# A change to a kernel

A Trainium2 kernel in raw Bass. Each change is traced through the code before it is run; then its result is given, and at the end why.

## The inputs

From the reference program:

~~~python
kernel_name = 'mk_xattn_seq_d2_seqx_r8_2ecdf2'
~~~

The reference program's inputs, by name, type and shape:

~~~text
x: float32 [64, 128, 128]
ctx_1024: float32 [64, 77, 128]
mask_Bx1xSxS2_ff0: float32 [64, 1, 128, 77]
mask_1x1xSxS2_ff0: float32 [1, 1, 128, 77]
mask_1xSxS2_bk1: bool [1, 128, 77]
L0_xattn_ln1_w: float32 [128]
L0_xattn_ln2_w: float32 [128]
L0_xattn_Wq: float32 [128, 1024]
L0_xattn_Wk: float32 [128, 256]
L0_xattn_Wv: float32 [128, 256]
L0_xattn_Wo: float32 [1024, 128]
L0_xattn_Wgate: float32 [128, 512]
L0_xattn_Wup: float32 [128, 512]
L0_xattn_Wdown: float32 [512, 128]
L1_xattn_position_encoding: float32 [1, 512, 128]
L1_xattn_content_bias: float32 [16, 64]
L1_xattn_position_bias: float32 [16, 64]
L1_xattn_segment_encoding: float32 [2, 16, 64]
L1_xattn_segment_bias: float32 [16, 64]
L1_xattn_Wq: float32 [128, 16, 64]
L1_xattn_Wk: float32 [128, 16, 64]
L1_xattn_Wv: float32 [128, 16, 64]
L1_xattn_Wr: float32 [128, 16, 64]
L1_xattn_Wo: float32 [128, 16, 64]
L1_xattn_ln1_gamma: float32 [128]
L1_xattn_ln1_beta: float32 [128]
L1_xattn_W1: float32 [128, 512]
L1_xattn_b1: float32 [512]
L1_xattn_W2: float32 [512, 128]
L1_xattn_b2: float32 [128]
L1_xattn_ln2_gamma: float32 [128]
L1_xattn_ln2_beta: float32 [128]
~~~

## The kernel

This version passes the check below. Parts that the changes do not touch are left out, as marked.

~~~python
from contextlib import ExitStack
import concourse.bass as bass
from concourse import mybir
F32 = mybir.dt.float32
U8 = mybir.dt.uint8
ALU = mybir.AluOpType
ACT = mybir.ActivationFunctionType
AX = mybir.AxisListType
B, S, C, H = 64, 128, 77, 128
NH, D = 16, 64
CC = NH // 2
GKV = 4
FF = 512
FC = FF // 128
J = S + C - 1
CW1 = C + 1
BANKS = [(0, 6), (6, 11), (11, 16)]
# ... lines 18 to 21 left out
EPS0, EPS1 = 1e-6, 1e-12
def at_least(eng, sem, value):
    if isinstance(value, int) and value <= 0:
        return
    eng.wait_ge(sem, value)
def upto_last(count):
    return min(count, B) if isinstance(count, int) else count
# ... lines 29 to 33 left out
        sp.nop(nofuse=True)
def by_pairs(eng, first, end, step):
    with eng.Fori(first // 2, end // 2) as half:
        for k in range(2):
            step(2 * half + (first % 2 + k), (first + k) % 2)
def active(b):
    return not isinstance(b, int) or 0 <= b < B
def steady_and_last(eng, step):
    for t in range(3):
        step(t, t % 2)
    by_pairs(eng, 3, B - 3, step)
    for t in range(B - 3, B + 2):
        step(t, t % 2)
def bcast_mid(ap, n):
    return ap.unsqueeze(1).to_broadcast([ap.shape[0], n, ap.shape[1]])
def bcast_last(ap, n):
    return ap.unsqueeze(2).to_broadcast([ap.shape[0], ap.shape[1], n])
def layer0(nc, d, x1T, ident, ps, halfneg):
    with ExitStack() as ctx:
        def sb(name, shape, dt=F32):
            return ctx.enter_context(nc.sbuf_tensor("l0_" + name, shape, dt))
# ... lines 55 to 58 left out
        wo = sb("wo", [128, CC, H])
# ... lines 60 to 64 left out
        XC = [sb(f"XC{p}", [128, 2, H]) for p in range(2)]
        XT = [sb(f"XT{p}", [128, S]) for p in range(2)]
        CT = [sb(f"CT{p}", [128, C]) for p in range(2)]
# ... lines 68 to 72 left out
        rstd = [sb(f"rstd{p}", [128, 2]) for p in range(2)]
# ... lines 74 to 76 left out
        VA = [sb(f"VA{p}", [C, GKV, D]) for p in range(2)]
# ... lines 78 to 82 left out
        P = sb("P", [128, NH, C])
        MX = sb("MX", [128, NH])
        PT = sb("PT", [C, NH, S])
        RS = sb("RS", [128, NH])
        AT = sb("AT", [128, CC, S])
# ... lines 88 to 96 left out
        HT = sb("HT", [128, FC, S])
# ... lines 98 to 107 left out
        s_ready, s_masked, s_max, s_centred, p_ready = (sem(n) for n in ("s_ready", "s_masked", "s_max", "s_centred", "p_ready"))
        pt_ready, pt_out = sem("pt_ready"), sem("pt_out")
        sum_ready, sum_inv, p_normed = sem("sum_ready"), sem("sum_inv"), sem("p_normed")
        pv_ready, at_out, wo_ready, xp_ready = sem("pv_ready"), sem("at_out"), sem("wo_ready"), sem("xp_ready")
# ... lines 112 to 117 left out
        def _(sp):
            def load(b, p):
                dma_after(sp, squared, b - 1)
                dma_after(sp, q_ready, 2 * (b - 1))
                dma_after(sp, kv_ready, b - 1)
                sp.dma_start(XC[p][:, 0, :], d["x"][b, :, :]).then_inc(x_in[p], 16)
                sp.dma_start(XC[p][0:C, 1, :], d["ctx"][b, :, :]).then_inc(x_in[p], 16)
                sp.dma_start(XT[p][:, :], d["xT"][b, :, :]).then_inc(x_in[p], 16)
                sp.dma_start(CT[p][:, :], d["ctxT"][:, b, :]).then_inc(x_in[p], 16)
# ... lines 127 to 154 left out
        def _(pe):
# ... lines 156 to 172 left out
            def weigh_values(m, p, k):
                pe.wait_ge(pt_out, 4 * m + 2 + 2 * k)
                for u in range(2):
                    g = 2 * k + u
                    mm = nc.tensor.matmul(ps[64 * u:64 * u + 64, 6 + k, :], VA[p][:, g, :],
                                          PT[:, 4 * g:4 * g + 4, :].rearrange("c n q -> c (n q)"), start=True, stop=True)
                mm.then_inc(pv_ready, 1)
# ... lines 180 to 191 left out
            def scores(f):
# ... lines 193 to 201 left out
            def project_out(m):
                pe.wait_ge(at_out, 2 * (m + 1))
                at_least(pe, hnt_out, m)
                for c in range(CC):
                    mm = nc.tensor.matmul(ps[:, 5, 0:H], AT[:, c, :], wo[:, c, :], start=(c == 0), stop=(c == CC - 1))
                mm.then_inc(wo_ready, 1)
            def transpose_normed(e):
                pe.wait_ge(hn_ready, e + 1)
                nc.tensor.transpose(ps[:, 5, 0:S], HN[:, :], ident[:, :]).then_inc(hnt_ready, 1)
# ... lines 211 to 217 left out
            def up(e):
                for k in range(FC):
                    mm = nc.tensor.matmul(ps[:, 4, k * S:(k + 1) * S], wgu[:, FF + k * 128:FF + (k + 1) * 128], HNT[:, :],
                                          start=True, stop=True)
                mm.then_inc(up_ready, 1)
            def down(e, p):
                pe.wait_ge(ht_ready, e + 1)
                for k in range(FC):
                    nc.tensor.matmul(ps[:, 3, 0:S], wd[:, k, :], HT[:, k, :], start=(k == 0), stop=False)
                nc.tensor.matmul(ps[:, 3, 0:S], XP[p][:, :], ident[:, :], start=False, stop=True).then_inc(down_ready, 1)
# ... lines 228 to 261 left out
        def _(act):
            def probs_evict(m):
                at_least(act, pv_ready, 2 * m)
                for g, bank in enumerate((6, 7, 0, 1)):
                    act.wait_ge(pt_ready, 4 * m + g + 1)
                    nc.scalar.copy(PT[:, 4 * g:4 * g + 4, :], ps[0:C, bank, :].rearrange("c (n q) -> c n q", n=4)).then_inc(pt_out, 1)
            def attn_evict(m):
                at_least(act, wo_ready, m)
                for k in range(2):
                    act.wait_ge(pv_ready, 2 * m + k + 1)
                    nc.scalar.copy(AT[:, 4 * k:4 * k + 4, :], ps[:, 6 + k, :].rearrange("c (n q) -> c n q", n=4)).then_inc(at_out, 1)
# ... lines 273 to 282 left out
            def normed_evict(e):
                act.wait_ge(hnt_ready, e + 1)
                at_least(act, up_ready, e)
                nc.scalar.copy(HNT[:, :], ps[:, 5, 0:S]).then_inc(hnt_out, 1)
# ... lines 287 to 290 left out
            def exps(f, k):
                act.wait_ge(s_centred, 2 * f + k + 1)
                nc.scalar.activation(P[:, 8 * k:8 * k + 8, :], P[:, 8 * k:8 * k + 8, :], ACT.Exp).then_inc(p_ready, 1)
# ... lines 294 to 333 left out
        def _(dve):
# ... lines 335 to 347 left out
            def normalise(f):
# ... lines 349 to 410 left out
            for p in range(2):
                last = nc.vector.memset(XC[p][:, :, :], 0.0)
# ... lines 413 to 423 left out
            nc.vector.tensor_scalar(wd[:, :, :], wd[:, :, :], 0.5, None, ALU.mult).then_inc(w_scaled, 1)
            steady_and_last(dve, step)
        @block.gpsimd
        def _(pool):
            def centre(f):
                for k in range(2):
                    pool.wait_ge(s_max, 2 * f + k + 1)
                    nc.gpsimd.tensor_tensor(P[:, 8 * k:8 * k + 8, :], P[:, 8 * k:8 * k + 8, :],
                                            bcast_last(MX[:, 8 * k:8 * k + 8], C), ALU.subtract).then_inc(s_centred, 1)
            def rope_cos(f):
                pool.wait_ge(q_out, 2 * (f + 1))
                at_least(pool, qt_ready, 2 * f)
                nc.gpsimd.tensor_tensor(QA[:, :, :], QE[:, :].rearrange("p (n d) -> p n d", d=D), bcast_mid(rope_q[:, 0:D], NH),
                                        ALU.mult).then_inc(q_cos, 1)
            def rope_sum(f):
                pool.wait_ge(q_cos, f + 1)
                pool.wait_ge(q_sin, f + 1)
                nc.gpsimd.tensor_tensor(QA[:, :, :], QA[:, :, :], QB[:, :, :], ALU.add).then_inc(q_roped, 1)
            def rope_keys(f):
# ... lines 443 to 451 left out
                nc.gpsimd.tensor_tensor(kb[:, :, h:], k[:, :, 0:h], bcast_mid(rope_k[:, D + h:], GKV), ALU.mult).then_inc(k_parts, 1)
                pool.wait_ge(k_parts, f + 1)
                nc.gpsimd.tensor_tensor(KA[:, :], KA[:, :], KB[:, :], ALU.add).then_inc(k_roped, 1)
            def rstd_x(f, p):
# ... lines 456 to 458 left out
                nc.gpsimd.tensor_tensor(rstd[p][:, :], ms[:, :], halfneg[:, 0:2], ALU.pow).then_inc(rstd_ready, 1)
# ... lines 460 to 480 left out
def prepare1(nc, d, t, ident, ones, ps):
    MT, GM, WT, U, DW, DC, ctxT = t["MT"], t["GM"], t["WT"], t["U"], t["DW"], t["DC"], t["ctxT"]
    with ExitStack() as ctx:
        def sb(name, shape, dt=F32):
            return ctx.enter_context(nc.sbuf_tensor("pr_" + name, shape, dt))
# ... lines 486 to 511 left out
        def _(pe):
# ... lines 513 to 527 left out
            pe.wait_ge(r_out, 2 * CC)
# ... lines 529 to 574 left out
        def _(dve):
            dve.wait_ge(w_in, 96)
            nc.vector.memset(U[:, :, :], 0.0).then_inc(dse_out, 0 + 1)
            nc.vector.tensor_tensor(dse[:, :], se1, se0, ALU.subtract).then_inc(small_out, 1)
            dve.wait_ge(small_out, 1)
            nc.vector.tensor_tensor(pr[:, 0, :], sbias, se0, ALU.mult)
            nc.vector.tensor_tensor(pr[:, 1, :], sbias, dse[:, :], ALU.mult).then_inc(small_out, 1)
            for c in range(CC):
                dve.wait_ge(r_ready, c + 1)
                nc.vector.tensor_scalar(rS[:, c, :], ps[:, c, 0:J], se0[:, c:c + 1], None, ALU.add).then_inc(rs_out, 1)
                nc.vector.tensor_copy(rT[:, c, :], ps[:, c, 0:J]).then_inc(r_out, 1)
            for c in range(CC):
                dve.wait_ge(r_out, c + 1)
                nc.vector.tensor_scalar(rT[:, c, :], rT[:, c, :], pb[:, c:c + 1], None, ALU.mult).then_inc(r_out, 1)
            s = 0
            for table in (GM, WT):
                for n in range(NH):
                    dve.wait_ge(step_ready, s + 1)
                    nc.vector.tensor_scalar(table[:, n, :], ps[:, s % 8, 0:J], SCALE, None, ALU.mult).then_inc(step_out, 1)
                    s += 1
            for g in range(4):
                dve.wait_ge(step_ready, s + 1)
                first = 8 * (g // 2) + g % 2
                nc.vector.tensor_scalar(MT[:, first:first + 7:2, :], ps[:, s % 8, :].rearrange("p (n h) -> p n h", n=4), SCALE, None,
                                        ALU.mult).then_inc(step_out, 1)
                s += 1
            for table in (cw, DW):
                for u in range(2):
                    dve.wait_ge(step_ready, s + 1)
                    nc.vector.tensor_scalar(table[:, u:NH:2], ps[:, s % 8, 0:CC], SCALE, None, ALU.mult).then_inc(step_out, 1)
                    s += 1
            for u in range(2):
                dve.wait_ge(step_ready, s + 1)
                nc.vector.tensor_scalar(bc[:, u:NH:2], ps[:, s % 8, 0:CC], SCALE, None, ALU.mult)
                nc.vector.tensor_scalar(DC[:, u:NH:2], ps[:, s % 8, CC:2 * CC], SCALE, None, ALU.mult).then_inc(step_out, 1)
                s += 1
            dve.wait_ge(step_out, s)
            nc.vector.tensor_tensor(WT[:, :, :], WT[:, :, :], bcast_last(bc[:, :], J), ALU.add).then_inc(consts, 1)
# ... lines 613 to 619 left out
def position_terms(nc, t, bd, x1T, ps):
    GM, WT, U = t["GM"], t["WT"], t["U"]
    with ExitStack() as ctx:
        def sb(name, shape, dt=F32):
            return ctx.enter_context(nc.sbuf_tensor("pt_" + name, shape, dt))
# ... lines 625 to 629 left out
        stored = [sem(f"stored{p}") for p in range(2)]
        block = ctx.enter_context(nc.Block())
        def loop(eng, step):
            step(0, 0)
            step(1, 1)
            by_pairs(eng, 2, S // 2, step)
        @block.scalar
        def _(act):
            def step(k, p):
                at_least(act, g_ready, 3 * (k - 1))
                nc.scalar.copy(xq[p][:, :, :], x1T[:, :, bass.ds(2 * k, 2)].rearrange("p b s -> p s b")).then_inc(xq_ready, 1)
            loop(act, step)
        @block.tensor
        def _(pe):
            def step(k, p):
                pe.wait_ge(xq_ready, k + 1)
                at_least(pe, w_added, 3 * (k - 1))
                for g, (a, z) in enumerate(BANKS):
                    nc.tensor.matmul(ps[:, 3 * p + g, 0:(z - a) * CW1], xq[p][:, :, :].rearrange("p s b -> p (s b)"),
                                     GM[:, a:z, bass.ds(S - 2 - 2 * k, CW1)], start=True, stop=True).then_inc(g_ready, 1)
            loop(pe, step)
        @block.vector
        def _(dve):
            def step(k, p):
                at_least(dve, stored[p], 16 * (k - p))
                for g, (a, z) in enumerate(BANKS):
                    dve.wait_ge(g_ready, 3 * k + g + 1)
                    nc.vector.tensor_tensor(ev[p][:, a:z, :], ps[:, 3 * p + g, 0:(z - a) * CW1].rearrange("p (n c) -> p n c", c=CW1),
                                            WT[:, a:z, bass.ds(S - 2 - 2 * k, CW1)], ALU.add).then_inc(w_added, 1)
            loop(dve, step)
        @block.gpsimd
        def _(pool):
            def step(k, p):
                pool.wait_ge(w_added, 3 * k + 3)
                nc.gpsimd.tensor_tensor(ev[p][:, :, :], ev[p][:, :, :], U[:, :, :], ALU.add).then_inc(u_added, 1)
            loop(pool, step)
        @block.sync
        def _(sp):
            def step(k, p):
                dma_after(sp, u_added, k + 1)
                for s in range(2):
                    sp.dma_start(bd[:, 2 * k + s, :], ev[p][64 * s:64 * s + 64, :, :].rearrange("b n c -> b (n c)")).then_inc(stored[p], 16)
            loop(sp, step)
            for p in range(2):
                sp.wait_ge(stored[p], 32 * (S // 4))
def layer1(nc, d, t, bd, out, x1T, ident, ps, halfneg):
    MT, DW, DC, ctxT = t["MT"], t["DW"], t["DC"], t["ctxT"]
    with ExitStack() as ctx:
        def sb(name, shape, dt=F32):
            return ctx.enter_context(nc.sbuf_tensor("l1_" + name, shape, dt))
        def sem(name):
            return ctx.enter_context(nc.semaphore("l1_" + name))
        wv = sb("wv", [128, NH * D])
        wo = sb("wo", [128, CC, H])
        w1 = sb("w1", [128, FF])
        w2 = sb("w2", [128, FC, H])
        b1 = sb("b1", [128, FC])
        rows = sb("rows", [128, 5, H])
        seg8 = sb("seg8", [128, C], U8)
        seg = sb("seg", [128, C])
        nm = sb("nm", [128, C])
        XT = [sb(f"XT{p}", [128, S]) for p in range(2)]
        CT = [sb(f"CT{p}", [128, C]) for p in range(2)]
        BD = [sb(f"BD{p}", [128, NH, CW1]) for p in range(2)]
        DS = sb("DS", [128, NH])
        T = sb("T", [128, NH, C])
        Z = sb("Z", [128, NH, 2, C])
        X1 = [sb(f"X1{p}", [128, H]) for p in range(2)]
        VA = [sb(f"VA{p}", [C, NH, D]) for p in range(2)]
        P = sb("P", [128, NH, C])
        MX = sb("MX", [128, NH])
        PT = sb("PT", [C, NH, S])
        RS = sb("RS", [128, NH])
        AT = sb("AT", [128, CC, S])
        Y = sb("Y", [128, 2, H])
        st = sb("st", [128, 2, 6])
        mv = sb("mv", [128, 2, 2])
        ve = sb("ve", [128, 2])
# ... lines 708 to 714 stand in the diff
        w_in = sem("w_in")
# ... lines 716 to 722 stand in the diff
        NW = 8
        block = ctx.enter_context(nc.Block())
        @block.sync
        def _(sp):
            def load(b, p):
                dma_after(sp, e["t_ready"], b - 1)
                v = bd[b, :, :].rearrange("(k s) e -> s k e", s=2)
                for s in range(2):
                    w = NH * CW1 - 1
                    sp.dma_start(BD[p][s:128:2, :, :].rearrange("q n c -> q (n c)")[:, 0:w], v[s, :, 1 - s:1 - s + w]).then_inc(bd_in[p], 16)
            load(0, 0)
            load(1, 1)
            for tile, n in ((wv, "wv1"), (w1, "w1"), (b1, "b1"), (seg8, "seg"), (nm, "cmask")):
                sp.dma_start(tile[:, :], d[n]).then_inc(w_in, 16)
# ... lines 737 to 766 stand in the diff
                    at_least(pe, e["s_added"], 3 * f)
                for k in range(3):
                    if part == 1:
                        pe.wait_ge(e["z_out"], 3 * f + k + 1)
                    a, z = Z_HEADS[3 * part + k]
                    for n in range(a, z):
                        w = 2 * C
# ... lines 774 to 817 stand in the diff
                else:
                    pe.wait_ge(e["s_added"], 3 * f)
# ... lines 820 to 878 stand in the diff
                if part == 0:
                    at_least(act, e["s_ready"], 3 * f)
                for k in range(3 * part, 3 * part + 3):
                    a, z = Z_HEADS[k]
                    act.wait_ge(e["z_ready"], 3 * f + k + 1)
# ... lines 884 to 898 stand in the diff
                for k in range(FC):
                    last = nc.scalar.activation(HT[:, k, :], ps[:, 6, k * S:(k + 1) * S], ACT.Relu, bias=b1[:, k:k + 1])
                last.then_inc(e["ht_out"], 1)
            def values_evict(f, p):
# ... lines 903 to 972 stand in the diff
                nc.vector.tensor_tensor(T[:, :, :], T[:, :, :], BD[p][:, :, 0:C], ALU.add).then_inc(e["t_ready"], 1)
            def add_max(f):
                at_least(dve, e["pt_ready"], 4 * f)
                at_least(dve, e["s_centred"], 3 * f)
                dve.wait_ge(e["t_ready"], f + 1)
                for k, (a, z) in enumerate(BANKS):
                    dve.wait_ge(e["s_ready"], 3 * f + k + 1)
                    nc.vector.tensor_tensor(P[:, a:z, :], ps[:, k, 0:(z - a) * C].rearrange("p (n c) -> p n c", c=C),
# ... lines 981 to 1048 stand in the diff
                    nc.gpsimd.tensor_tensor(P[:, a:z, :], P[:, a:z, :], bcast_last(MX[:, a:z], C), ALU.subtract) \
                        .then_inc(e["s_centred"], 1)
            def segments(f):
# ... lines 1052 to 1089 stand in the diff
            return ctx.enter_context(nc.sbuf_tensor(name, shape, dt))
        ps = ctx.enter_context(nc.psum_tensor("ps", [128, 8, BANK], F32))
        bd = nc.dram_tensor("bd_scratch", [B, S, NH * CW1], F32, kind="Internal").ap()
        ident = sb("ident", [128, 128])
        ones = sb("ones", [128, 128])
        halfneg = sb("halfneg", [128, 2])
        x1T = sb("x1T", [128, B, S])
        c_in = ctx.enter_context(nc.semaphore("c_in"))
        with nc.Block() as block:
            @block.sync
            def _(sp):
                sp.dma_start(ident[:, :], d["ident"]).then_inc(c_in, 16)
                sp.wait_ge(c_in, 16)
            @block.vector
            def _(dve):
                nc.vector.memset(ones[:, :], 1.0)
                nc.vector.memset(halfneg[:, :], -0.5)
        layer0(nc, d, x1T, ident, ps, halfneg)
        t = {"MT": sb("MT", [128, NH, H]), "DW": sb("DW", [128, NH]), "DC": sb("DC", [128, NH]), "ctxT": sb("ctxT", [128, B, C])}
        with nc.sbuf_tensor("GM", [128, NH, J], F32) as GM, nc.sbuf_tensor("WT", [128, NH, J], F32) as WT, \
                nc.sbuf_tensor("U", [128, NH, CW1], F32) as U:
            t.update(GM=GM, WT=WT, U=U)
            prepare1(nc, d, t, ident, ones, ps)
            position_terms(nc, t, bd, x1T, ps)
        layer1(nc, d, t, bd, out, x1T, ident, ps, halfneg)
def layouts(i):
# ... lines 1116 to 1124 left out
    d["mask"] = a["mask_Bx1xSxS2_ff0"].reshape(B, S, C)
    d["cmask"] = a["mask_1x1xSxS2_ff0"].reshape(S, C)
    d["seg"] = a["mask_1xSxS2_bk1"].reshape(S, C)
    d["wq0"] = a[L0 + "Wq"].reshape(H, NH, D)[:, order].reshape(H, NH * D)
    d["wkv0"] = np.concatenate([a[L0 + "Wk"], a[L0 + "Wv"]], axis=1)
    d["wo0"] = a[L0 + "Wo"].reshape(NH, D, H)[order].reshape(CC, 128, H).transpose(1, 0, 2)
    d["wgu"] = np.concatenate([a[L0 + "Wgate"], a[L0 + "Wup"]], axis=1)
    d["wd"] = a[L0 + "Wdown"].reshape(FC, 128, H).transpose(1, 0, 2)
    d["lns"] = np.stack([a[L0 + "ln1_w"], a[L0 + "ln2_w"]], axis=1)
    d["wqT"] = a[L1 + "Wq"].reshape(H, CC, 128).transpose(2, 1, 0)
    d["wkT"] = a[L1 + "Wk"].reshape(H, CC, 128).transpose(2, 1, 0)
    d["wr1"] = a[L1 + "Wr"].reshape(H, NH * D)
# ... lines 1137 to 1139 left out
    d["small"] = np.stack([s.reshape(CC, 128).T for s in small], axis=1)
    d["wv1"] = a[L1 + "Wv"].reshape(H, NH * D)
    d["wo1"] = a[L1 + "Wo"].reshape(H, CC, 128).transpose(2, 1, 0)
    d["w1"] = a[L1 + "W1"]
    d["w2"] = a[L1 + "W2"].reshape(FC, 128, H).transpose(1, 0, 2)
    d["b1"] = a[L1 + "b1"].reshape(FC, 128).T
    d["rows"] = np.stack([a[L1 + n] for n in ("ln1_gamma", "ln1_beta", "b2", "ln2_gamma", "ln2_beta")])
    inv = (1.0 / 10000.0 ** (np.arange(0, D, 2, dtype=np.float32) / np.float32(D))).astype(np.float32)
    ang = np.arange(S, dtype=np.float32)[:, None] * inv[None, :]
# ... lines 1149 to 1151 left out
    d["ident"] = np.eye(128, dtype=np.float32)
    return {k: np.ascontiguousarray(v) for k, v in d.items()}
def kernel(**inputs):
# ... lines 1155 to 1162 left out
    out = nc.dram_tensor("out_0_dram", (B, S, H), F32, kind="ExternalOutput").ap()
# ... lines 1164 to 1166 left out
~~~

## The check

Each version is built for the chip and then run in the instruction-level simulator with its race detector on. The run must end, and the outputs must be finite and agree with the reference within bounds. A version can fail by a data race, a semaphore race, a deadlock, NaN or inf, wrong values, a read of memory that it has not written, or a refusal by the build. The simulator fills memory that was never written with NaN and refuses most reads of bytes that still belong to an earlier tile.

## Change 1, to the kernel above

~~~diff
--- before.py
+++ after.py
@@ -708,7 +708,7 @@
         rs = sb("rs", [128, 2])
         NRM = sb("NRM", [128, 2, H])
         Z1 = sb("Z1", [128, H])
-        ZB = sb("ZB", [128, H])
+        ZB = [sb(f"ZB{p}", [128, H]) for p in range(2)]
         ZT = sb("ZT", [128, S])
         HT = sb("HT", [128, FC, S])
         OUT = [sb(f"OUT{p}", [128, H]) for p in range(2)]
@@ -716,7 +716,7 @@
         bd_in = [sem(f"bd_in{p}") for p in range(2)]
         stored = [sem(f"stored{p}") for p in range(2)]
         names = ("seg_ready xt_ready dd_ready ds_ready t_seg bd_masked t_ready z_ready z_out v_ready v_out s_ready s_added s_max "
-                 "s_centred p_ready pt_ready pt_out pt_out_v sum_ready sum_inv p_normed pv_ready at_out wo_ready "
+                 "s_centred p_ready pt_ready pt_out sum_ready sum_inv p_normed pv_ready at_out wo_ready "
                  "y_ready stat1 var1 rstd1 nrm1 z1_ready zb_ready zt_ready zt_out h_ready ht_out down_ready "
                  "w_ready stat2 var2 rstd2 nrm2 out_ready").split()
         e = {n: sem(n) for n in names}
@@ -737,30 +737,29 @@
             sp.dma_start(wo[:, :, :], d["wo1"]).then_inc(w_in, 16)
             sp.dma_start(w2[:, :, :], d["w2"]).then_inc(w_in, 16)
             sp.dma_start(rows[:, :, :], d["rows"].partition_broadcast(128)).then_inc(w_in, 16)
-            def step(b, p):
-                load(b, p)
-                store(b - 3, 1 - p)
             def store(b, p):
                 dma_after(sp, e["out_ready"], b + 1)
                 sp.dma_start(out[b, :, :], OUT[p][:, :]).then_inc(stored[p], 16)
-            load(2, 0)
-            by_pairs(sp, 3, B - 1, step)
-            step(B - 1, 1)
-            store(B - 3, 1)
-            store(B - 2, 0)
-            store(B - 1, 1)
+            def step(b, p):
+                load(b, p)
+                store(b - 5, 1 - p)
+            for b in range(2, 5):
+                load(b, b % 2)
+            step(5, 1)
+            by_pairs(sp, 6, B, step)
+            for b in range(B - 5, B):
+                store(b, b % 2)
             for p in range(2):
                 sp.wait_ge(stored[p], 16 * (B // 2))
         @block.tensor
         def _(pe):
-            def rows_and_segments(f, p, rows_of=True, more=True):
-                if rows_of:
-                    at_least(pe, e["pt_out_v"], f)
-                    at_least(pe, e["v_out"], 2 * f + 2)
-                    mm = nc.tensor.transpose(ps[:, 7, 128:256], XT[p][:, :], ident[:, :])
-                if more:
+            def rows_and_segments(f, p):
+                at_least(pe, e["zt_out"], f - 1)
+                if active(f):
+                    mm = nc.tensor.transpose(ps[:, 3, 128:256], XT[p][:, :], ident[:, :])
+                if active(f + 1):
                     pe.wait_ge(e["xt_ready"], f + 2)
-                    mm = nc.tensor.matmul(ps[:, 7, 0:NH], XT[1 - p][:, :], DW[:, :], start=True, stop=True)
+                    mm = nc.tensor.matmul(ps[:, 3, 0:NH], XT[1 - p][:, :], DW[:, :], start=True, stop=True)
                 mm.then_inc(e["dd_ready"], 1)
             def fold_context(f, part):
                 if part == 0:
@@ -774,44 +773,6 @@
                         mm = nc.tensor.matmul(ps[:, k, (n - a) * w:(n - a + 1) * w], MT[:, n, :],
                                               ctxT[:, bass.ds(f, 2), :].rearrange("p b c -> p (b c)"), start=True, stop=True)
                     mm.then_inc(e["z_ready"], 1)
-            def transpose_probs(m, groups):
-                if groups[0] == 0:
-                    at_least(pe, e["at_out"], 2 * m)
-                    at_least(pe, e["w_ready"], m - 1)
-                for g in groups:
-                    bank = (3, 4, 5, 7)[g]
-                    pe.wait_ge(e["p_normed"], 3 * m + min(g + 1, 3))
-                    if g >= 2:
-                        pe.wait_ge(e["v_out"], min(2 * m + g + 1, 2 * B) if isinstance(m, int) else 2 * m + g + 1)
-                    if g == 3:
-                        pe.wait_ge(e["ds_ready"], m + 2)
-                    for n in range(4 * g, 4 * g + 4):
-                        mm = nc.tensor.transpose(ps[0:C, bank, (n % 4) * S:(n % 4 + 1) * S], P[:, n, :], ident[:, :])
-                    mm.then_inc(e["pt_ready"], 1)
-            def transpose_normed(b):
-                pe.wait_ge(e["z1_ready"], b + 1)
-                nc.tensor.transpose(ps[:, 6, 0:S], Z1[:, :], ident[:, :]).then_inc(e["zt_ready"], 1)
-            def up(b):
-                pe.wait_ge(e["zt_out"], b + 1)
-                for k in range(FC):
-                    mm = nc.tensor.matmul(ps[:, 6, k * S:(k + 1) * S], w1[:, k * 128:(k + 1) * 128], ZT[:, :], start=True, stop=True)
-                mm.then_inc(e["h_ready"], 1)
-            def weigh_values(m, p, k):
-                pe.wait_ge(e["pt_out"], 3 * m + 2 + k)
-                if k == 1:
-                    pe.wait_ge(e["pt_out_v"], m + 1)
-                for c in range(4 * k, 4 * k + 4):
-                    for u in range(2):
-                        mm = nc.tensor.matmul(ps[64 * u:64 * u + 64, 3 + k, (c % 4) * S:(c % 4 + 1) * S], VA[p][:, 2 * c + u, :],
-                                              PT[:, 2 * c + u, :], start=True, stop=True)
-                mm.then_inc(e["pv_ready"], 1)
-            def values(f, p):
-                at_least(pe, e["w_ready"], f - 2)
-                at_least(pe, e["pt_out"], 3 * (f - 1))
-                pe.wait_ge(e["ds_ready"], f + 1)
-                for k, bank in enumerate((5, 7)):
-                    nc.tensor.matmul(ps[0:C, bank, :], CT[p][:, :], wv[:, k * 512:(k + 1) * 512], start=True, stop=True) \
-                        .then_inc(e["v_ready"], 1)
             def scores(f, p):
                 if p == 0:
                     pe.wait_ge(e["z_out"], 3 * f + 6)
@@ -820,59 +781,84 @@
                 for k, (a, z) in enumerate(BANKS):
                     nc.tensor.matmul(ps[:, k, 0:(z - a) * C], XT[p][:, :], Z[:, a:z, p, :],
                                      start=True, stop=True).then_inc(e["s_ready"], 1)
+            def values(f, p):
+                at_least(pe, e["at_out"], 2 * f)
+                for k in range(2):
+                    nc.tensor.matmul(ps[0:C, 4 + k, :], CT[p][:, :], wv[:, k * 512:(k + 1) * 512], start=True, stop=True) \
+                        .then_inc(e["v_ready"], 1)
+            def transpose_probs(m):
+                pe.wait_ge(e["ds_ready"], m + 2)
+                for g, bank in enumerate((3, 4, 5, 3)):
+                    pe.wait_ge(e["p_normed"], 3 * m + min(g + 1, 3))
+                    if g == 1:
+                        pe.wait_ge(e["v_out"], 2 * (m + 1))
+                    if g == 3:
+                        pe.wait_ge(e["pt_out"], 4 * m + 1)
+                    for n in range(4 * g, 4 * g + 4):
+                        mm = nc.tensor.transpose(ps[0:C, bank, (n % 4) * S:(n % 4 + 1) * S], P[:, n, :], ident[:, :])
+                    mm.then_inc(e["pt_ready"], 1)
+            def weigh_values(m, p, k):
+                pe.wait_ge(e["pt_out"], 4 * m + 2 + 2 * k)
+                for c in range(4 * k, 4 * k + 4):
+                    for u in range(2):
+                        mm = nc.tensor.matmul(ps[64 * u:64 * u + 64, 4 + k, (c % 4) * S:(c % 4 + 1) * S], VA[p][:, 2 * c + u, :],
+                                              PT[:, 2 * c + u, :], start=True, stop=True)
+                mm.then_inc(e["pv_ready"], 1)
+            def project_out(m):
+                pe.wait_ge(e["at_out"], 2 * (m + 1))
+                at_least(pe, e["w_ready"], m - 1)
+                for c in range(CC):
+                    mm = nc.tensor.matmul(ps[:, 7, 0:H], AT[:, c, :], wo[:, c, :], start=(c == 0), stop=(c == CC - 1))
+                mm.then_inc(e["wo_ready"], 1)
+            def transpose_normed(b):
+                pe.wait_ge(e["z1_ready"], b + 1)
+                nc.tensor.transpose(ps[:, 3, 0:S], Z1[:, :], ident[:, :]).then_inc(e["zt_ready"], 1)
+            def up(b):
+                pe.wait_ge(e["zt_out"], b + 1)
+                at_least(pe, e["ht_out"], b)
+                for k in range(FC):
+                    mm = nc.tensor.matmul(ps[:, 6, k * S:(k + 1) * S], w1[:, k * 128:(k + 1) * 128], ZT[:, :], start=True, stop=True)
+                mm.then_inc(e["h_ready"], 1)
             def down(b):
                 pe.wait_ge(e["ht_out"], b + 1)
-                at_least(pe, e["w_ready"], b)
+                pe.wait_ge(e["y_ready"], upto_last(b + 2))
                 for k in range(FC):
-                    mm = nc.tensor.matmul(ps[:, 5, 0:H], HT[:, k, :], w2[:, k, :], start=(k == 0), stop=(k == FC - 1))
+                    mm = nc.tensor.matmul(ps[:, 7, 0:H], HT[:, k, :], w2[:, k, :], start=(k == 0), stop=(k == FC - 1))
                 mm.then_inc(e["down_ready"], 1)
-            def project_out(m, p):
-                pe.wait_ge(e["at_out"], 2 * (m + 1))
-                for c in range(CC):
-                    mm = nc.tensor.matmul(ps[:, 6, 0:H], AT[:, c, :], wo[:, c, :], start=(c == 0), stop=(c == CC - 1))
-                mm.then_inc(e["wo_ready"], 1)
-            def step(t, p, front=True, mid=True, end=True, more=True):
-                if front:
+            def step(t, p):
+                if active(t):
+                    transpose_probs(t)
+                if p == 1 and active(t + 1):
+                    fold_context(t + 1, 1)
+                if active(t):
+                    weigh_values(t, p, 0)
+                    weigh_values(t, p, 1)
+                if active(t - 1):
+                    transpose_normed(t - 1)
+                if active(t - 2):
+                    down(t - 2)
+                if active(t + 1):
+                    scores(t + 1, 1 - p)
+                if active(t + 1) or active(t + 2):
+                    rows_and_segments(t + 1, 1 - p)
+                if active(t - 1):
+                    up(t - 1)
+                if active(t + 1):
                     values(t + 1, 1 - p)
-                    if p == 1:
-                        fold_context(t + 1, 0)
-                if mid:
-                    transpose_probs(t, (0, 1, 2))
-                if end:
-                    transpose_normed(t - 1)
-                if mid:
-                    transpose_probs(t, (3,))
-                if front and p == 1:
-                    fold_context(t + 1, 1)
-                if mid:
-                    weigh_values(t, p, 0)
-                if end:
-                    up(t - 1)
-                if mid:
-                    weigh_values(t, p, 1)
-                if front:
-                    scores(t + 1, 1 - p)
-                    rows_and_segments(t + 1, 1 - p, more=more)
-                if end:
-                    down(t - 1)
-                if mid:
-                    project_out(t, p)
+                if active(t):
+                    project_out(t)
+                if p == 0 and active(t + 2):
+                    fold_context(t + 2, 0)
             pe.wait_ge(w_in, 16 * NW)
-            rows_and_segments(-1, 1, rows_of=False)
-            step(-1, 1, mid=False, end=False)
-            step(0, 0, end=False)
-            step(1, 1)
-            step(2, 0)
-            by_pairs(pe, 3, B - 3, step)
-            step(B - 3, 1)
-            step(B - 2, 0, more=False)
-            step(B - 1, 1, front=False)
-            step(B, 0, front=False, mid=False)
+            for t in range(-3, 0):
+                step(t, t % 2)
+            steady_and_last(pe, step)
         @block.scalar
         def _(act):
             def fetch(f, p):
                 if not isinstance(f, int) or f >= 2:
                     act.wait_ge(e["dd_ready"], f)
+                    act.wait_ge(e["v_ready"], 2 * (f - 1))
                 nc.scalar.copy(XT[p][:, :], x1T[:, f, :])
                 nc.scalar.copy(CT[p][:, :], ctxT[:, f, :]).then_inc(e["xt_ready"], 1)
             def fold_evict(f, part):
@@ -884,15 +870,23 @@
                     nc.scalar.copy(Z[:, a:z, :, :].rearrange("p n b c -> p (n b c)"), ps[:, k % 3, 0:(z - a) * 2 * C]) \
                         .then_inc(e["z_out"], 1)
             def probs_evict(m):
-                for g, bank in enumerate((3, 4, 5)):
+                at_least(act, e["pv_ready"], 2 * m)
+                for g, bank in enumerate((3, 4, 5, 3)):
                     act.wait_ge(e["pt_ready"], 4 * m + g + 1)
-                    if g == 0:
-                        at_least(act, e["pv_ready"], 2 * m)
                     nc.scalar.copy(PT[:, 4 * g:4 * g + 4, :], ps[0:C, bank, :].rearrange("c (n q) -> c n q", n=4)).then_inc(e["pt_out"], 1)
+            def attn_evict(m):
+                at_least(act, e["wo_ready"], m)
+                for k in range(2):
+                    act.wait_ge(e["pv_ready"], 2 * m + k + 1)
+                    nc.scalar.copy(AT[:, 4 * k:4 * k + 4, :], ps[:, 4 + k, :].rearrange("c (n q) -> c n q", n=4)).then_inc(e["at_out"], 1)
             def normed_evict(b):
                 act.wait_ge(e["zt_ready"], b + 1)
                 at_least(act, e["h_ready"], b)
-                nc.scalar.copy(ZT[:, :], ps[:, 6, 0:S]).then_inc(e["zt_out"], 1)
+                nc.scalar.copy(ZT[:, :], ps[:, 3, 0:S]).then_inc(e["zt_out"], 1)
+            def exps(f):
+                for k, (a, z) in enumerate(BANKS):
+                    act.wait_ge(e["s_centred"], 3 * f + k + 1)
+                    nc.scalar.activation(P[:, a:z, :], P[:, a:z, :], ACT.Exp).then_inc(e["p_ready"], 1)
             def relu(b):
                 act.wait_ge(e["h_ready"], b + 1)
                 at_least(act, e["down_ready"], b)
@@ -903,70 +897,32 @@
                 at_least(act, e["pv_ready"], 2 * (f - 1))
                 for k in range(2):
                     act.wait_ge(e["v_ready"], 2 * f + k + 1)
-                    nc.scalar.copy(VA[p][:, 8 * k:8 * k + 8, :], ps[0:C, 5 + 2 * k, :].rearrange("c (n d) -> c n d", d=D)).then_inc(e["v_out"], 1)
-            def exps(f):
-                for k, (a, z) in enumerate(BANKS):
-                    act.wait_ge(e["s_centred"], 3 * f + k + 1)
-                    nc.scalar.activation(P[:, a:z, :], P[:, a:z, :], ACT.Exp).then_inc(e["p_ready"], 1)
-            def attn_evict(m):
-                at_least(act, e["wo_ready"], m)
-                for k in range(2):
-                    act.wait_ge(e["pv_ready"], 2 * m + k + 1)
-                    nc.scalar.copy(AT[:, 4 * k:4 * k + 4, :], ps[:, 3 + k, :].rearrange("c (n q) -> c n q", n=4)).then_inc(e["at_out"], 1)
-            def step(t, p, front=True, mid=True, end=True, more=True):
-                if front and more:
-                    fetch(t + 2, p)
-                if front:
+                    nc.scalar.copy(VA[p][:, 8 * k:8 * k + 8, :], ps[0:C, 4 + k, :].rearrange("c (n d) -> c n d", d=D)).then_inc(e["v_out"], 1)
+            def step(t, p):
+                if active(t):
+                    probs_evict(t)
+                if p == 1 and active(t + 1):
+                    fold_evict(t + 1, 1)
+                if active(t):
+                    attn_evict(t)
+                if active(t - 1):
+                    normed_evict(t - 1)
+                if active(t + 1):
+                    exps(t + 1)
+                if active(t - 1):
+                    relu(t - 1)
+                if active(t + 1):
                     values_evict(t + 1, 1 - p)
-                    if p == 1:
-                        fold_evict(t + 1, 0)
-                if mid:
-                    probs_evict(t)
-                if front and p == 1:
-                    fold_evict(t + 1, 1)
-                if end:
-                    normed_evict(t - 1)
-                    relu(t - 1)
-                if mid:
-                    attn_evict(t)
-                if front:
-                    exps(t + 1)
+                if active(t + 3):
+                    fetch(t + 3, 1 - p)
+                if p == 0 and active(t + 2):
+                    fold_evict(t + 2, 0)
             act.wait_ge(w_in, 16 * NW)
-            fetch(0, 0)
-            step(-1, 1, mid=False, end=False)
-            step(0, 0, end=False)
-            step(1, 1)
-            step(2, 0)
-            by_pairs(act, 3, B - 3, step)
-            step(B - 3, 1)
-            step(B - 2, 0, more=False)
-            step(B - 1, 1, front=False)
-            step(B, 0, front=False, mid=False)
+            for t in range(-3, 0):
+                step(t, t % 2)
+            steady_and_last(act, step)
         @block.vector
         def _(dve):
-            def rows_and_segments(f, p, rows_of=True, more=True):
-                dve.wait_ge(e["dd_ready"], f + 2)
-                if more:
-                    at_least(dve, e["t_seg"], f + 1)
-                    last = nc.vector.tensor_tensor(DS[:, :], ps[:, 7, 0:NH], DC[:, :], ALU.add)
-                if rows_of:
-                    at_least(dve, e["y_ready"], f - 1)
-                    last = nc.vector.tensor_copy(X1[p][:, :], ps[:, 7, 128:256])
-                last.then_inc(e["ds_ready"], 1)
-            def probs_evict(m):
-                dve.wait_ge(e["pt_ready"], 4 * (m + 1))
-                at_least(dve, e["pv_ready"], 2 * m)
-                nc.vector.tensor_copy(PT[:, 12:16, :], ps[0:C, 7, :].rearrange("c (n q) -> c n q", n=4)).then_inc(e["pt_out_v"], 1)
-            def normalise(f):
-                for k, (a, z) in enumerate(BANKS):
-                    dve.wait_ge(e["p_ready"], 3 * f + k + 1)
-                    at_least(dve, e["p_normed"], 3 * f)
-                    nc.vector.tensor_reduce(RS[:, a:z], P[:, a:z, :], AX.X, ALU.add).then_inc(e["sum_ready"], 1)
-                    dve.wait_ge(e["sum_ready"], 3 * f + k + 1)
-                    nc.vector.reciprocal(RS[:, a:z], RS[:, a:z]).then_inc(e["sum_inv"], 1)
-                    dve.wait_ge(e["sum_inv"], 3 * f + k + 1)
-                    nc.vector.tensor_tensor(P[:, a:z, :], P[:, a:z, :], bcast_last(RS[:, a:z], C), ALU.mult) \
-                        .then_inc(e["p_normed"], 1)
             def add_positions(f, p):
                 dve.wait_ge(e["t_seg"], f + 1)
                 dve.wait_ge(e["bd_masked"], f + 1)
@@ -981,68 +937,83 @@
                                             T[:, a:z, :], ALU.add).then_inc(e["s_added"], 1)
                     dve.wait_ge(e["s_added"], 3 * f + k + 1)
                     nc.vector.tensor_reduce(MX[:, a:z], P[:, a:z, :], AX.X, ALU.max).then_inc(e["s_max"], 1)
-            def layer_norm(k, b, source_ready, outp, done, scale_row, shift_row):
-                stat, var, rstd, nrm = (e[n + str(k + 1)] for n in ("stat", "var", "rstd", "nrm"))
-                dve.wait_ge(source_ready, b + 1)
-                at_least(dve, stat, 2 * b)
-                nc.vector.bn_stats(st[:, k, :], Y[:, k, :]).then_inc(stat, 1)
-                dve.wait_ge(stat, 2 * b + 1)
-                dve.nop(nofuse=True)
-                nc.vector.bn_aggr(mv[:, k, :], st[:, k, :]).then_inc(stat, 1)
-                dve.wait_ge(stat, 2 * b + 2)
-                nc.vector.tensor_scalar(ve[:, k:k + 1], mv[:, k, 1:2], EPS1, None, ALU.add).then_inc(var, 1)
-                nc.vector.scalar_tensor_tensor(NRM[:, k, :], Y[:, k, :], mv[:, k, 0:1], rows[:, scale_row, :],
-                                               ALU.subtract, ALU.mult).then_inc(nrm, 1)
-                dve.wait_ge(nrm, b + 1)
-                dve.wait_ge(rstd, b + 1)
-                nc.vector.scalar_tensor_tensor(outp, NRM[:, k, :], rs[:, k:k + 1], rows[:, shift_row, :],
-                                               ALU.mult, ALU.add).then_inc(done, 1)
-            def norm1(m, p):
-                dve.wait_ge(e["wo_ready"], m + 1)
-                nc.vector.tensor_tensor(Y[:, 0, :], ps[:, 6, 0:H], X1[p][:, :], ALU.add).then_inc(e["y_ready"], 1)
-                at_least(dve, e["zt_ready"], m)
-                at_least(dve, e["zb_ready"], m)
-                layer_norm(0, m, e["y_ready"], Z1[:, :], e["z1_ready"], 0, 1)
-            def mlp_residual(b):
+            def rows_and_segments(f, p):
+                dve.wait_ge(e["dd_ready"], f + 2)
+                if active(f + 1):
+                    at_least(dve, e["t_seg"], f + 1)
+                    last = nc.vector.tensor_tensor(DS[:, :], ps[:, 3, 0:NH], DC[:, :], ALU.add)
+                if active(f):
+                    at_least(dve, e["y_ready"], f - 1)
+                    last = nc.vector.tensor_copy(X1[p][:, :], ps[:, 3, 128:256])
+                last.then_inc(e["ds_ready"], 1)
+            def normalise(f):
+                for k, (a, z) in enumerate(BANKS):
+                    dve.wait_ge(e["p_ready"], 3 * f + k + 1)
+                    at_least(dve, e["p_normed"], 3 * f)
+                    nc.vector.tensor_reduce(RS[:, a:z], P[:, a:z, :], AX.X, ALU.add).then_inc(e["sum_ready"], 1)
+                    dve.wait_ge(e["sum_ready"], 3 * f + k + 1)
+                    nc.vector.reciprocal(RS[:, a:z], RS[:, a:z]).then_inc(e["sum_inv"], 1)
+                    dve.wait_ge(e["sum_inv"], 3 * f + k + 1)
+                    nc.vector.tensor_tensor(P[:, a:z, :], P[:, a:z, :], bcast_last(RS[:, a:z], C), ALU.mult) \
+                        .then_inc(e["p_normed"], 1)
+            def mlp_residual(b, p):
                 dve.wait_ge(e["down_ready"], b + 1)
                 dve.wait_ge(e["zb_ready"], b + 1)
-                nc.vector.tensor_tensor(Y[:, 1, :], ps[:, 5, 0:H], ZB[:, :], ALU.add).then_inc(e["w_ready"], 1)
-            def norm2(b, p):
-                at_least(dve, stored[p], 8 * (b - p))
-                layer_norm(1, b, e["w_ready"], OUT[p][:, :], e["out_ready"], 3, 4)
-            def step(t, p, front=True, mid=True, end=True, more=True):
-                if mid:
-                    probs_evict(t)
-                if front:
-                    add_positions(t + 1, 1 - p)
+                nc.vector.tensor_tensor(Y[:, 1, :], ps[:, 7, 0:H], ZB[p][:, :], ALU.add).then_inc(e["w_ready"], 1)
+            def attn_residual(m, p):
+                dve.wait_ge(e["wo_ready"], m + 1)
+                nc.vector.tensor_tensor(Y[:, 0, :], ps[:, 7, 0:H], X1[p][:, :], ALU.add).then_inc(e["y_ready"], 1)
+            def norms(m, p):
+                which = [(k, b) for k, b in ((0, m), (1, m - 2)) if active(b)]
+                stat, var, rstd, nrm = ([e[f"{n}{k + 1}"] for k in range(2)] for n in ("stat", "var", "rstd", "nrm"))
+                for k, b in which:
+                    dve.wait_ge((e["y_ready"], e["w_ready"])[k], b + 1)
+                    at_least(dve, stat[k], 2 * b)
+                    nc.vector.bn_stats(st[:, k, :], Y[:, k, :]).then_inc(stat[k], 1)
+                for k, b in which:
+                    dve.wait_ge(stat[k], 2 * b + 1)
+                    dve.nop(nofuse=True)
+                    nc.vector.bn_aggr(mv[:, k, :], st[:, k, :]).then_inc(stat[k], 1)
+                for k, b in which:
+                    dve.wait_ge(stat[k], 2 * b + 2)
+                    nc.vector.tensor_scalar(ve[:, k:k + 1], mv[:, k, 1:2], EPS1, None, ALU.add).then_inc(var[k], 1)
+                for k, b in which:
+                    nc.vector.scalar_tensor_tensor(NRM[:, k, :], Y[:, k, :], mv[:, k, 0:1], rows[:, 3 * k, :],
+                                                   ALU.subtract, ALU.mult).then_inc(nrm[k], 1)
+                for k, b in which:
+                    if k == 0:
+                        at_least(dve, e["zt_ready"], b)
+                        at_least(dve, e["zb_ready"], b)
+                        to, done = Z1, e["z1_ready"]
+                    else:
+                        at_least(dve, stored[p], 8 * (b - p))
+                        to, done = OUT[p], e["out_ready"]
+                    dve.wait_ge(nrm[k], b + 1)
+                    dve.wait_ge(rstd[k], b + 1)
+                    nc.vector.scalar_tensor_tensor(to[:, :], NRM[:, k, :], rs[:, k:k + 1], rows[:, 3 * k + 1, :],
+                                                   ALU.mult, ALU.add).then_inc(done, 1)
+            def step(t, p):
+                if active(t + 1):
                     add_max(t + 1)
-                if end:
-                    mlp_residual(t - 1)
-                if front:
-                    rows_and_segments(t + 1, 1 - p, more=more)
+                if active(t - 2):
+                    mlp_residual(t - 2, p)
+                if active(t + 1) or active(t + 2):
+                    rows_and_segments(t + 1, 1 - p)
+                if active(t + 1):
                     normalise(t + 1)
-                if mid:
-                    norm1(t, p)
-                if end:
-                    norm2(t - 1, 1 - p)
+                if active(t):
+                    attn_residual(t, p)
+                norms(t, p)
+                if active(t + 2):
+                    add_positions(t + 2, p)
             dve.wait_ge(w_in, 16 * NW)
             nc.vector.tensor_copy(seg[:, :], seg8[:, :])
             nc.vector.tensor_scalar(nm[:, :], nm[:, :], -1e30, None, ALU.mult).then_inc(e["seg_ready"], 1)
-            rows_and_segments(-1, 1, rows_of=False)
-            step(-1, 1, mid=False, end=False)
-            step(0, 0, end=False)
-            step(1, 1)
-            step(2, 0)
-            by_pairs(dve, 3, B - 3, step)
-            step(B - 3, 1)
-            step(B - 2, 0, more=False)
-            step(B - 1, 1, front=False)
-            step(B, 0, front=False, mid=False)
+            for t in range(-3, 0):
+                step(t, t % 2)
+            steady_and_last(dve, step)
         @block.gpsimd
         def _(pool):
-            def masked_positions(f, p):
-                pool.wait_ge(bd_in[p], 16 * (f - p) + 32)
-                nc.gpsimd.tensor_tensor(BD[p][:, :, 0:C], BD[p][:, :, 0:C], bcast_mid(nm[:, :], NH), ALU.add).then_inc(e["bd_masked"], 1)
             def centre(f):
                 for k, (a, z) in enumerate(BANKS):
                     pool.wait_ge(e["s_max"], 3 * f + k + 1)
@@ -1052,38 +1023,34 @@
                 pool.wait_ge(e["ds_ready"], f + 1)
                 at_least(pool, e["s_added"], 3 * f)
                 nc.gpsimd.tensor_tensor(T[:, :, :], bcast_mid(seg[:, :], NH), bcast_last(DS[:, :], C), ALU.mult).then_inc(e["t_seg"], 1)
+            def masked_positions(f, p):
+                pool.wait_ge(bd_in[p], 16 * (f - p) + 32)
+                nc.gpsimd.tensor_tensor(BD[p][:, :, 0:C], BD[p][:, :, 0:C], bcast_mid(nm[:, :], NH), ALU.add).then_inc(e["bd_masked"], 1)
             def rstd(k, b):
                 pool.wait_ge(e[f"var{k + 1}"], b + 1)
                 nc.gpsimd.tensor_tensor(rs[:, k:k + 1], ve[:, k:k + 1], halfneg[:, 0:1], ALU.pow).then_inc(e[f"rstd{k + 1}"], 1)
-            def residual_bias(m):
+            def residual_bias(m, p):
                 pool.wait_ge(e["z1_ready"], m + 1)
-                at_least(pool, e["w_ready"], m)
-                nc.gpsimd.tensor_tensor(ZB[:, :], Z1[:, :], rows[:, 2, :], ALU.add).then_inc(e["zb_ready"], 1)
-            def step(t, p, front=True, mid=True, end=True, more=True):
-                if front:
+                at_least(pool, e["w_ready"], m - 1)
+                nc.gpsimd.tensor_tensor(ZB[p][:, :], Z1[:, :], rows[:, 2, :], ALU.add).then_inc(e["zb_ready"], 1)
+            def step(t, p):
+                if active(t + 1):
                     centre(t + 1)
-                if mid:
+                if active(t + 2):
+                    segments(t + 2)
+                if active(t):
                     rstd(0, t)
-                if end:
-                    rstd(1, t - 1)
-                if mid:
-                    residual_bias(t)
-                if front and more:
-                    masked_positions(t + 2, p)
-                    segments(t + 2)
+                if active(t - 2):
+                    rstd(1, t - 2)
+                if active(t):
+                    residual_bias(t, p)
+                if active(t + 3):
+                    masked_positions(t + 3, 1 - p)
             pool.wait_ge(w_in, 16 * NW)
             pool.wait_ge(e["seg_ready"], 1)
-            masked_positions(0, 0)
-            segments(0)
-            step(-1, 1, mid=False, end=False)
-            step(0, 0, end=False)
-            step(1, 1)
-            step(2, 0)
-            by_pairs(pool, 3, B - 3, step)
-            step(B - 3, 1)
-            step(B - 2, 0, more=False)
-            step(B - 1, 1, front=False)
-            step(B, 0, front=False, mid=False)
+            for t in range(-3, 0):
+                step(t, t % 2)
+            steady_and_last(pool, step)
 def build(nc, d, out):
     with ExitStack() as ctx:
         def sb(name, shape, dt=F32):
~~~

### Trace

1. Hunks in order.
 - `ZB` becomes a pair.
 - `pt_out_v` is dropped from the semaphore names.
 - SP: loads run further ahead, and stores lag by five.
 - PE: new `values`, `transpose_probs`, `weigh_values`, `project_out`, `down` and `rows_and_segments` on banks 3, 4, 5, 6, 7, with a new step order driven by `steady_and_last` (t = -3 to 65).
 - ACT: all four probability evictions move here, `fetch` gains a `v_ready` wait, and `values_evict` and `attn_evict` use banks 4 and 5.
 - DVE: `probs_evict` goes, the two layer norms are fused in `norms`, and the MLP residual runs at t-2.
 - Pool: `masked_positions` runs at t+3 and `residual_bias` takes a parity.

2. SP. After `load(0)` and `load(1)` come `load` 2, 3, 4, then `step(5, 1)` with `store(0, 0)`. Pairs cover b = 6 to 63 with stores 1 to 58, and the tail stores 59 to 63. That is 32 stores per parity, matching `16 * (B // 2)`. `load(b)` needs `t_ready` b-1, which `add_positions(b-2)` gives in DVE step b-4. `store(b-5)` needs `out_ready` b-4, from DVE step b-3. The following load, b+1, is needed by Pool step b-2. No cycle. `OUT[p]` for b waits `stored[p]` at 8*(b-p): for b=2 that is 16, which is store 0. Closed.

3. Fold and scores, banks 0 to 2. t=-2: `fold_context(0, 0)`. t=-1: `fold_context(0, 1)` waits `z_out` 1..3, then `scores(0, 0)` waits `z_out` 6. At t=0, `fold_context(2, 0)` waits `s_added` 6, from `add_max(0)` and `add_max(1)` in DVE steps -1 and 0. ACT's `fold_evict(2, 0)` waits `s_ready` 6, from PE's `scores(1)` in step 0. Ordered and free of a cycle.

4. `fetch(f)` overwrites `XT` and `CT` of f-2. `dd_ready` f comes from `rows_and_segments(f-2)`, which follows `scores(f-2)` on PE. `v_ready` 2*(f-1) comes from `values(f-2)`. The PE starts and completes matmuls in program order, as the Trainium skill's TensorE page states, so both readers are finished. f=2 in ACT step -1 waits `dd_ready` 2 and `v_ready` 2, both from PE step -1. The added wait covers the moved `values`.

5. Banks 4 and 5. `transpose_probs(t)` group 1 waits `v_out` 2*(t+1), so both value banks are evicted. `weigh_values` k=0 waits `pt_out` 4t+2 (groups 0 and 1 out), and k=1 waits 4t+4. `values(t+1)` waits `at_out` 2*(t+1). Group 3 returns to bank 3 after `pt_out` 4t+1. Each reuse is closed by its own wait, and the DVE copy of group 3 vanished together with all its waits.

6. Bank 3 in a middle trip, t=10. `transpose_probs(10)` waits `ds_ready` 12, which is DVE's `rows_and_segments(10)`. `transpose_normed(9)` follows `pt_out` 44. `rows_and_segments(11)` waits `zt_out` 10, which is `normed_evict(9)`. The middle is ordered.

7. Bank 3 in the first trips. Is DVE's read from `rows_and_segments(-1)` finished before PE's `rows_and_segments(0)` writes the bank? At t=-2 PE writes `ps[:, 3, 0:NH]` and sets `dd_ready` to 1; DVE then reads it in `nc.vector.tensor_tensor(DS[:, :], ps[:, 3, 0:NH], DC[:, :], ALU.add)` and sets `ds_ready` to 1. At t=-1 PE does `fold_context(0, 1)`, `scores(0, 0)` and `rows_and_segments(0, 0)`.
 - Its waits are `z_out` up to 6, `zt_out` -1 (skipped by `at_least`), and `xt_ready` 2.
 - `z_out` 6 comes from ACT fold evictions, which wait `z_ready`, and `s_ready` 0, which is skipped. `xt_ready` 2 comes from `fetch(1)`, which waits nothing of DVE.
 - `transpose_probs`, which holds `pe.wait_ge(e["ds_ready"], m + 2)`, is inactive at t=-1.
 The removed `values` held `pe.wait_ge(e["ds_ready"], f + 1)`, which at f=0 ordered exactly this pair; its replacement waits only `at_out` 0, is skipped, and stands after the rows anyway. So the transpose into columns 128:256 and the matmul into 0:16 of bank 3 are unordered with DVE's read of columns 0:16. The long fold work between them usually keeps them apart in time, but no semaphore does.

8. Bank 7 in the middle. `down(b)` waits `y_ready` b+2. In DVE step b+1, `mlp_residual(b-1)` precedes `attn_residual(b+1)`, so that count covers both readers of the bank. `project_out(m)` waits `w_ready` m-1, which is `mlp_residual(m-2)`. For m=1 that is 0 and skipped, but `transpose_normed(0)` in PE step 1 waits `z1_ready` 1, which follows `y_ready` 1. Closed.

9. Bank 7 at the end. `down(62)` in step 64 waits `upto_last(64)` = 64. `down(63)` in step 65 waits `upto_last(65)` = 64, the same count. `y_ready` 64 comes from DVE step 63, where only `mlp_residual(61)` has run; `mlp_residual(62)` is in DVE step 64. No `project_out` runs in step 64. The other wait is `ht_out` 64, from `relu(63)`, which depends on `h_ready` 64 and `down_ready` 63. `up(63)` depends on `zt_out` 64, which goes back to `z1_ready` 64, again DVE step 63. Nothing waits `w_ready` 63. Hence `down(63)` may write `ps[:, 7, 0:H]` while `mlp_residual(62)` reads it. The old `at_least(pe, e["w_ready"], b)` in `down` gave that order.

10. `ZB[p]`: `residual_bias(m)` waits `w_ready` m-1, so `mlp_residual(m-2)` has read that parity. `Z1` is rewritten after `zt_ready` and `zb_ready` b. `X1[p]` for f waits `y_ready` f-1. `BD[p]` for f is masked after `bd_in[p]` reaches 16*(f-p)+32. In `norms`, the statistic reads wait `stat`, and the last operation waits `nrm` and `rstd`. These close.

11. Progress, DVE step t: `add_max(t+1)` needs `scores(t+1)`. Before it PE needs `z1_ready` t, `ht_out` t-1 and `y_ready` t, all from steps up to t-1. `project_out(t)` needs `w_ready` t-1, given early in DVE step t. No cycle. SBUF grows by 512 bytes per partition, which is small.

12. Two unordered pairs are found: bank 3 at the start (step 7) and bank 7 at the end (step 9). The start pair is met first. The Trainium skill's PSUM page calls for semaphore guards per bank and quadrant. Both gaps follow from printed waits, so a detector that goes by ordering should report a data race. The remaining doubt is that in time the accesses probably lie far apart.

Verdict before the run: it fails with a data race (chance of passing: 21 in 100).

### Result

The version failed with a data race.

~~~text
PsumBankConflict: PSUM bank conflict (core 0): PE WRITE(ps) and the earlier DVE READ(ps) both use PSUM bank 3, partitions 0-31, and nothing orders them: the earlier instruction is DVE instruction #1691 and engine PE is only synchronized with DVE instructions through #1688.
Prior Instruction I-4302 : DVE TensorTensor wait:S[l1_dd_ready]>=1 out=[dt.float32@l1_DS_set:[[16, 128], [1, 16]]] in=[dt.float32@ps_set+1536:[[4096, 128], [1, 16]], dt.float32@DC_set:[[16, 128], [1, 16]]] op=AluOpType.add  update:S[l1_ds_ready]++1
Current Instruction I-3106 :  PE Matmult out=[dt.float32@ps_set+1664:[[4096, 128], [1, 128]]] in=[dt.float32@ident_set:[[128, 128], [1, 128]], dt.float32@l1_XT0_set:[[128, 128], [1, 128]]] start_tensor_calc=True stop_tensor_calc=True is_transpose=True tile_size=(128, 128) tile_position=(0, 0) 
~~~

## Trying a fix

Step 7 found this: DVE #1691 reads columns 0:16 of bank 3 under `l1_dd_ready` >= 1, while PE's transpose from `l1_XT0` writes columns 128:256, PE being synchronized only through #1688. PE must wait for `ds_ready`. Step 9's slip in `down` needs `w_ready`.

~~~diff
--- before.py
+++ after.py
@@ -756,4 +756,5 @@
             def rows_and_segments(f, p):
                 at_least(pe, e["zt_out"], f - 1)
+                at_least(pe, e["ds_ready"], f + 1)
                 if active(f):
                     mm = nc.tensor.transpose(ps[:, 3, 128:256], XT[p][:, :], ident[:, :])
@@ -823,4 +824,5 @@
                 pe.wait_ge(e["ht_out"], b + 1)
                 pe.wait_ge(e["y_ready"], upto_last(b + 2))
+                at_least(pe, e["w_ready"], b)
                 for k in range(FC):
                     mm = nc.tensor.matmul(ps[:, 7, 0:H], HT[:, k, :], w2[:, k, :], start=(k == 0), stop=(k == FC - 1))
~~~

At f=0 the transpose now waits `ds_ready` 1, which DVE gives in step -2 needing only `dd_ready` 1; later trips already wait that count in `transpose_probs`. `down(63)` now waits `w_ready` 63, given in DVE step 64 after `down(62)`, so no cycle appears. Two waits add no storage and no increments. The remaining risk is a further fault hidden by the first, in the many reordered steps or lines left out. Chance of passing: 88 in 100.

The patched version passed the check.

The pass confirms that both patched waits can be met and that no race is left for the detector; the patched version was not run on a chip. The `ds_ready` wait cures the reported pair and gives up only that overlap. The `w_ready` line was not tested alone.

## Why change 1 failed

The rule that decides the case is in the message and in the Trainium skill's PSUM page: guard per bank and quadrant, even for disjoint columns. Before the change this data used bank 7, and `values(0)` stood ahead of the rows with `pe.wait_ge(e["ds_ready"], f + 1)`.

On a chip, overlap would raise `PSUM_COLLISION`, and a late DVE read could find new data in columns 0:16. Fold work lies between the two accesses, so whether they ever meet is not run.

The trace in hindsight. Step 7 decided the case and holds. Its remark that the fold work "usually keeps them apart in time" is a guess, not run. Step 1 is wrong in two details: only the fourth probability eviction moves to ACT, which already did the other three, and bank 6 is used by `up`, which its list does not name. Step 9's "Nothing waits `w_ready` 63" is too broad: DVE's own `norms` waits for it in step 64, but no wait that leads to `down(63)` does, so the gap stands.

The result settles the doubt in step 12: the simulator reports a missing order. Step 9's second gap recounts correctly from the code: `down(62)` and `down(63)` both wait `y_ready` 64, while `mlp_residual(62)` gives `w_ready` 63 only in DVE step 64. No message shows it. The patched version closes it with `at_least(pe, e["w_ready"], b)` in `down`, but no run had the first gap closed and this one open.

To carry over. When a change moves PSUM data to another bank and reorders the steps of a pipeline, check the start-up and drain trips, where `at_least` skips counts and `upto_last` repeats one. For each write to a bank that another engine used before, name the wait, direct or through other engines, that follows that engine's last access.
